# A change to a kernel

A Trainium2 kernel in raw Bass. Each change is traced through the code before it is run; then its result is given, and at the end why.

## The inputs

From the reference program:

~~~python
kernel_name = 'mk_gnn_resnorm_d2_gnn_r8_e57a64'
~~~

The reference program's inputs, by name, type and shape:

~~~text
x: float32 [12500, 64]
src: int32 [400000]
dst: int32 [400000]
L0_gnn_W1: float32 [128, 64]
L0_gnn_b1: float32 [64]
L0_gnn_W2: float32 [64, 64]
L0_gnn_b2: float32 [64]
L1_gnn_W: float32 [64, 256]
L1_gnn_att_src: float32 [1, 4, 64]
L1_gnn_att_dst: float32 [1, 4, 64]
L1_gnn_bias: float32 [64]
~~~

## The kernel

This version passes the check below. Parts that the changes do not touch are left out, as marked.

~~~python
import concourse.bass as bass
from concourse import mybir
from contextlib import ExitStack
N, E, D, H = 12500, 400000, 64, 4
P = 128
NB = -(-N // P)
LAST = N - (NB - 1) * P
TG = 8
GE = TG * P
GS = 8
TS = TG * GS
NT = E // P
NG = -(-E // GE)
NS = -(-NG // GS)
G = NS * GS
T = G * TG
EP = T * P
XW = D + 1 + H
UW = H * (D + 1)
YW = UW + H + 1
BIG = 2.0 ** 100
STEPS = G + NB - 1
PAST = GS + 3
BF = 3 * D
PADNODE = 1000000
NC = -(-NT // P)
RL = NT - (NC - 1) * P
NU = -(-NC // 4)
NCH = 7
BC = NB // NCH
LN_OPS = 7
EPS = 1e-5
def build(nc, x, src, dst, W1, b1, W2, b2, W, att_src, att_dst, bias, out, q_dram, x_dram, srcT_dram,
          dstT_dram, dst_dram):
    f32, i32, bf16 = mybir.dt.float32, mybir.dt.int32, mybir.dt.bfloat16
    ALU, ACT, AX = mybir.AluOpType, mybir.ActivationFunctionType, mybir.AxisListType
    ds = bass.ds
    ctx = ExitStack()
    with ctx:
        def sb(name, shape, dt=f32):
            return ctx.enter_context(nc.sbuf_tensor(name, shape, dt))
        def sem(name):
            return ctx.enter_context(nc.semaphore(name))
# ... lines 44 to 46 left out
        S = sb("S", [P, 4 * TG, P], bf16)
        ST = sb("ST", [P, TG, P], bf16)
        Y = sb("Y", [P, TG, YW])
# ... lines 50 to 56 left out
        edgeM = sb("edgeM", [P, 2 * TS, H])
# ... lines 58 to 60 left out
        identb = sb("identb", [P, P], bf16)
        iotaf = rowX[:, 0:P]
        iota = sb("iota", [P, P], bf16)
        blk = sb("blk", [P, NB])
        Bt = sb("Bt", [1, GS + G + 1], i32)
        rel = sb("rel", [P, TG], bf16)
        adst = sb("adst", [P, NB, H])
        adp = sb("adp", [P, NB, 3, H], bf16)
        Mx = sb("Mx", [P, NB, H])
        adx = sb("adx", [P, TG, H])
        zz = sb("zz", [P, 2, TG, H])
        lz = sb("lz", [P, 2, TG, H])
        dw = sb("dw", [P, TG, H])
        wb = sb("wb", [P, TG, H])
        nz = sb("nz", [P, 3, H])
        mnew = sb("mnew", [P, H])
        warm = sb("warm", [P, 2])
        dd = sb("dd", [P, 2, H])
        ee = sb("ee", [P, 2, H])
        Tm = sb("Tm", [P, H, D + 1])
# ... lines 81 to 99 left out
        pu = ctx.enter_context(nc.psum_tensor("pu", [P, 2 * 512], f32))
        ps = [ctx.enter_context(nc.psum_tensor(f"ps{i}", [P, 512], f32)) for i in range(6)]
# ... lines 102 to 104 left out
        acc = state[:, :].rearrange("p (b h d) -> p b h d", h=H, d=D + 1)
        g0 = big[:, 0:TS * BF].bitcast(bf16).rearrange("p (t k d) -> p t k d", k=3, d=D)
        g0r = big[:, 0:TS * BF].bitcast(bf16).rearrange("p (t d) -> p t d", d=BF)
        g1 = big[:, 0:2 * TS * XW].rearrange("p (t d) -> p t d", d=XW)
# ... lines 109 to 111 left out
        az2 = Yf[:, 2 * TG * D:3 * TG * D]
        h2 = Yf[:, 3 * TG * D:4 * TG * D]
        h2p = rowX[:, 0:3 * TG * D // 2].bitcast(bf16).rearrange("p (k c) -> p k c", k=3)
        h1T = rowA[:, 0:4 * P].rearrange("p (t e) -> p t e", e=P)
        Sf = S[:, 2 * TG:4 * TG, :].rearrange("p t n -> p (t n)").bitcast(f32).rearrange("p (t n) -> p t n", n=P)
# ... lines 117 to 123 left out
        s = {n: sem("s_" + n) for n in names}
        idx_in = [sem("idx_in0"), sem("idx_in1")]
        dst_in = [sem("dst_in0"), sem("dst_in1")]
        gath = [[sem(f"gath{l}{p}") for p in range(2)] for l in range(2)]
        row_in = sem("row_in")
        free_d = sem("free_d")
        gdone = sem("gdone")
        LAGS = [{"rel": 0, "S": 0, "stp0": 0, "stp1": 0, "sts0": 0, "sts1": 0, "z0": 0, "z1": 0, "az0": 0,
                 "az1": 0, "h0": 1, "h1": 1, "htp0": 1, "htp1": 1, "hts0": 1, "hts1": 1, "z2": 1, "az2": 1,
                 "h2": 2, "hi": 2, "rest": 2, "mid": 2, "lo": 2, "U": 3, "acc": 4},
                {"rel": 0, "S": 0, "stp0": 0, "stp1": 0, "sts0": 0, "sts1": 0, "ad": 1, "adx": 1, "zz": 1,
                 "lz": 1, "dw": 1, "w": 1, "sf0": 1, "sf1": 2, "y0": 2, "y1": 2, "U0": 2, "U1": 2, "nz": 3,
                 "nl": 3, "np": 3, "mnew": 3, "dd": 3, "e": 3, "mb": 3, "tm": 3, "old": 3, "acc": 3}]
        L = [{n: sem(f"l{l}_{n}") for n in LAGS[l]} for l in range(2)]
        class Turn:
            def __init__(self, eng, l, sn, r=0, b=0, tail=-1):
                self.eng, self.l, self.sn, self.r, self.b, self.tail = eng, l, sn, r, b, tail
                self.values = {}
            def has(self, lag):
                return lag > self.tail
            def after(self, stage, back):
                if back not in self.values:
                    value = self.sn + (PAST + 1 - back)
                    self.values[back] = value if isinstance(value, int) else self.eng.snap(value)
                self.eng.wait_ge(L[self.l][stage], self.values[back])
        class Past:
            def __init__(self, eng, name, n, top):
                self.eng, self.top = eng, top
                self.regs = [eng.alloc_register(f"{name}{j}") for j in range(n)]
                for x in self.regs:
                    eng.reg_mov(x, 0)
            def back(self, n):
                return self.eng.snap(self.regs[n - 1], min_val=0, max_val=self.top)
            def push(self, value):
                for a, b in zip(self.regs[::-1], self.regs[-2::-1]):
                    self.eng.reg_mov(a, b)
                self.eng.reg_mov(self.regs[0], value)
        def tails(eng, l, turn):
            for k in range(4 if l == 0 else 3):
                turn(Turn(eng, l, STEPS + k, tail=k))
        def prime(eng, l, names):
            for n in names.split():
                eng.sem_inc(L[l][n], PAST - LAGS[l][n])
        spl = sem("split")
        clean = sem("clean")
        dvs = sem("sg_chain")
        sgp, sgv = sem("sg_pe"), sem("sg_dve")
        lnv = sem("ln_dve")
# ... lines 172 to 179 left out
        def supers(eng, body):
            with eng.Fori(0, NS // 2) as q:
                body(q * 2, q, 0)
                body(q * 2 + 1, q, 1)
            if NS % 2:
                body(NS - 1, NS // 2, 0)
        def apart(eng):
            eng.sem_inc(idle, 1)
        def steps(eng, l, i, first, turn):
            apart(eng)
            with eng.Fori(0, GS) as r:
                g = i * GS + r
                b0 = eng.snap(first, min_val=0, max_val=NB - 1)
                b1 = eng.value_load(Bt[0:1, ds(g + (GS + 1), 1)], min_val=0, max_val=NB - 1)
                with eng.Fori(b0, b1 + 1) as b:
                    turn(Turn(eng, l, eng.snap(g + b), r, b))
                eng.reg_mov(first, b1)
        def first_block(eng, name):
            first = eng.alloc_register(name)
            eng.reg_mov(first, eng.value_load(Bt[0:1, GS:GS + 1], min_val=0, max_val=NB - 1))
            return first
        @block.sync
        def _(sp):
# ... lines 203 to 233 left out
            for l in range(2):
                def chunk(i, q, half):
                    sp.wait_ge(gdone, i + (l * NS + 1))
                    sp.dma_start(idx[:, half, :], srcT_dram[:, ds(i * TS, TS)]).then_inc(idx_in[half], 16)
                    sp.wait_ge(free_d, i + (l * NS + 1))
                    sp.dma_start(dstc[:, half, :], dstT_dram[:, ds(i * TS, TS)]).then_inc(dst_in[half], 16)
                    if l:
                        sp.wait_ge(sgv, i * 4 + 1)
                        for h in range(H):
                            sp.dma_start(rowD[h * GS:(h + 1) * GS, :],
                                         dst_dram[ds(i * (GS * GE), GS * GE)].rearrange("(g e) -> g e", g=GS)
                                         ).then_inc(row_in, 16)
# ... lines 246 to 248 left out
                if l == 0:
                    sp.wait_ge(tab1["v"], 2 * (NB // 2) + 1)
                    sp.dma_start(x_dram.rearrange("(b p) d -> p b d", p=P), x1).then_inc(x_out, 16)
            sp.wait_ge(L[1]["acc"], STEPS + PAST)
            for h in range(H):
                sp.dma_start(wf[(h % 2) * D:(h % 2 + 1) * D, h // 2, :], W[:, h * D:(h + 1) * D]
# ... lines 255 to 262 left out
        def _(pool):
            nc.gpsimd.iota(iotaf[:, :], [[1, P]], base=0, channel_multiplier=0,
                           allow_small_or_imprecise_dtypes=True).then_inc(s["cst"], 1)
            nc.gpsimd.iota(blk[:, :], [[P, NB]], base=0, channel_multiplier=0,
                           allow_small_or_imprecise_dtypes=True).then_inc(s["cst"], 1)
            nc.gpsimd.memset(ident[:, :], 0.0).then_inc(s["idn"], 1)
            pool.wait_ge(s["idn"], 1)
            nc.gpsimd.affine_select(out=ident[:, :], in_=ident[:, :], compare_op=ALU.not_equal, fill=1.0,
                                    base=0, pattern=[[-1, P]], channel_multiplier=1).then_inc(s["idn"], 1)
            for l in range(2):
# ... lines 273 to 278 left out
                def gathers(i, q, half):
                    n = q + 1 + (0 if l == 0 else (NS - NS // 2 if half == 0 else NS // 2))
                    pool.wait_ge(idx_in[half], n * 16)
                    gone = pool.value_load(Bt[0:1, ds(i * GS, 1)], min_val=0, max_val=NB - 1)
                    pool.wait_ge(L[l]["y1" if l else "z1"], i * GS + gone + (PAST - GS))
                    apart(pool)
                    for t in range(TS):
                        o = (g1 if l else g0r)[:, half * TS + t, :]
                        nc.gpsimd.indirect_dma_start(
                            o, None, x_dram if l else q_dram,
                            bass.IndirectOffsetOnAxis(ap=idx[:, half, t:t + 1], axis=0)
                        ).then_inc(gath[l][half], 16)
                supers(pool, gathers)
        @block.vector
        def _(dve):
            v = nc.vector
            count = [0]
            def link(ins):
                count[0] += 1
                ins.then_inc(vch, 1)
                dve.wait_ge(vch, count[0])
# ... lines 300 to 333 left out
            link(v.tensor_copy(b2p[:, 1, :], b2r[:, 1, :]))
            v.tensor_tensor(b2p[:, 2, :], b2r[:, 1, :], b2p[:, 1, :], ALU.subtract).then_inc(s["b2"], 1)
            dve.wait_ge(s["cst"], 2)
            dve.wait_ge(s["idn"], 2)
            link(v.tensor_copy(iota[:, :], iotaf[:, :]))
            v.tensor_copy(identb[:, :], ident[:, :]).then_inc(s["idb"], 1)
            with dve.Fori(0, NB // 2) as k:
                dve.wait_ge(tab0["m"], k + 1)
# ... lines 342 to 344 left out
                def part(n):
                    return pq[:, ds(k * 2, 2), n, :]
                def split(n, ins):
                    ins.then_inc(spl, 1)
                    dve.wait_ge(spl, k * 3 + n)
                split(1, v.tensor_copy(part(0), pv))
                split(2, v.tensor_tensor(res, pv, part(0), ALU.subtract))
                split(3, v.tensor_copy(part(1), res))
                v.tensor_tensor(part(2), res, part(1), ALU.subtract).then_inc(tab0["v"], 1)
            def hv(ap, h):
                return ap[:, h * 4:(h + 1) * 4, :]
            def onehot(k, half, buf):
                k.after("S", 1)
                v.tensor_scalar(rel[:, :], dstc[:, half, ds(k.r * TG, TG)], blk[:, ds(k.b, 1)], None,
                                ALU.subtract).then_inc(L[k.l]["rel"], 1)
                k.after("rel", 0)
                v.tensor_tensor(S[:, ds(buf, TG), :], iota[:, :].unsqueeze(1).to_broadcast([P, TG, P]),
                                rel[:, :].unsqueeze(2).to_broadcast([P, TG, P]),
                                ALU.is_equal).then_inc(L[k.l]["S"], 1)
            blocks = Past(dve, "block", 4, NB - 1)
            def turn0(half):
                m = L[0]
                def turn(k):
                    if k.has(4):
                        b = blocks.back(4 - max(k.tail, 0))
                        k.after("U", 4)
                        k.after("acc", 5)
                        v.tensor_tensor(x0[:, ds(b, 1), :], x0[:, ds(b, 1), :],
                                        ps[6][:, 0:D].unsqueeze(1), ALU.add).then_inc(m["acc"], 1)
                    if k.has(0):
                        onehot(k, half, (k.sn % 4) * TG)
                    if k.has(2):
                        k.after("az2", 2)
                        if k.tail >= 0:
                            k.after("lo", 3)
                        v.tensor_tensor(h2, ps[7][:, :], az2, ALU.max).then_inc(m["h2"], 1)
                    if k.has(1):
                        for h in range(2):
                            k.after(f"az{h}", 1)
                            v.tensor_tensor(hv(h1, h), ps[4 + h][:, 0:256].rearrange("p (t d) -> p t d", d=D),
                                            hv(az1, h), ALU.max).then_inc(m[f"h{h}"], 1)
                    if k.has(2):
                        k.after("hi", 2)
                        v.tensor_tensor(h2, h2, h2p[:, 0, :], ALU.subtract).then_inc(m["rest"], 1)
                        k.after("mid", 2)
                        v.tensor_tensor(h2p[:, 2, :], h2, h2p[:, 1, :], ALU.subtract).then_inc(m["lo"], 1)
                    if k.has(0):
                        blocks.push(k.b)
                return turn
            first0 = first_block(dve, "first0")
            def steps0(i, q, half):
                dve.wait_ge(dst_in[half], (q + 1) * 16)
                steps(dve, 0, i, first0, turn0(half))
                dve.sem_inc(free_d, 1)
            prime(dve, 0, "rel S h0 h1 h2 rest lo acc")
            dve.sem_inc(free_d, 2)
            for n in (2, 3, 4, 5, 6, 7):
# ... lines 402 to 407 left out
            tails(dve, 0, turn0(0))
            dve.wait_ge(L[0]["acc"], STEPS + PAST)
            link(v.memset(x1[:, :, D:D + 1], 1.0))
            def norm(first, y, o):
                base = first
                with dve.Fori(0, NCH) as c:
# ... lines 414 to 417 left out
                    def lk(ins):
                        k[0] += 1
                        ins.then_inc(lnv, 1)
                        dve.wait_ge(lnv, c * LN_OPS + (base * NCH * LN_OPS + k[0]))
# ... lines 422 to 425 left out
                    lk(v.tensor_reduce(vv, ln_t, AX.X, ALU.add))
                    v.tensor_scalar(vv, vv, 1.0 / D, EPS, ALU.mult, ALU.add).then_inc(lna, 1)
                    dve.wait_ge(lna, c * 2 + (base * 2 * NCH + 2))
                    apart(dve)
# ... lines 430 to 432 left out
            with dve.Fori(0, NB // 2) as k:
# ... lines 434 to 436 left out
                pv = ps[5][:, 0:4 * H].rearrange("p (b c) -> p b c", b=2)
                v.tensor_copy(x1[:, ds(k * 2, 2), D + 1:XW], pv[:, :, 0:H]).then_inc(tab1["v"], 1)
                v.tensor_copy(adst[:, ds(k * 2, 2), :], pv[:, :, H:2 * H]).then_inc(tab1["v"], 1)
            dve.wait_ge(tab1["v"], 2 * (NB // 2) + 1)
            link(v.tensor_copy(adp[:, :, 0, :], adst[:, :, :]))
            link(v.tensor_tensor(Mx[:, :, :], adst[:, :, :], adp[:, :, 0, :], ALU.subtract))
            link(v.tensor_copy(adp[:, :, 1, :], Mx[:, :, :]))
            link(v.tensor_tensor(adp[:, :, 2, :], Mx[:, :, :], adp[:, :, 1, :], ALU.subtract))
            link(v.tensor_tensor(Mx[:, :, :], x1[:, :, D + 1:XW], adst[:, :, :], ALU.add))
            link(v.scalar_tensor_tensor(Mx[:, :, :], Mx[:, :, :], 0.2, Mx[:, :, :], ALU.mult, ALU.max))
            for h in range(H):
                link(v.tensor_copy(acc[:, :, h, :], x1[:, :, 0:D + 1]))
            link(v.memset(S[:, :, :], 0.0))
            link(v.memset(rowR[:, 0:1], -BIG))
            link(v.memset(rowR[:, GE:GE + 1], -BIG))
            link(v.memset(ps[2][:, :], 0.0))
            link(v.memset(ps[6][:, :], 0.0))
            link(v.memset(ps[7][:, :], 0.0))
            link(v.memset(Y[:, :, :], 0.0))
            link(v.memset(mnew[:, :], 0.0))
            link(v.memset(warm[:, :], 0.0))
            link(v.memset(wb[:, :, :], 0.0))
            prime(dve, 1, "rel S adx zz lz dw y0 y1 nz nl np mnew dd old acc")
            dve.sem_inc(clean, 1)
            def maxima(i, q, half):
                def lk(n, ins):
                    ins.then_inc(dvs, 1)
                    dve.wait_ge(dvs, i * 8 + n)
                dve.wait_ge(row_in, i * (16 * H) + 16 * H)
                lk(1, v.tensor_tensor(rowR[:, 1:GE], rowD[:, 1:GE], rowD[:, 0:GE - 1], ALU.not_equal))
                lk(2, v.tensor_scalar(rowR[:, 1:GE], rowR[:, 1:GE], -BIG, None, ALU.mult))
                dve.wait_ge(gath[1][half], q * (16 * TS) + 16 * TS)
                dve.sem_inc(gdone, 1)
                gt = g1[:, half * TS:(half + 1) * TS, D + 1:XW].rearrange("p (g j) h -> p j h g", j=TG)
                for h in range(H):
                    a = v.tensor_copy(edgeA[:, :, h * GS:(h + 1) * GS], gt[:, :, h, :])
                a.then_inc(sgv, 1)
                dve.wait_ge(sgp, i * 2 + 1)
                for h in range(2):
                    lk(3 + h, v.tensor_tensor_scan(rowF[:, h * 512:h * 512 + 512],
                                                   rowR[:, h * 512:h * 512 + 512], ps[3 + h][0:32, :],
                                                   -BIG if h == 0 else rowF[:, 511:512], ALU.add, ALU.max))
                rowM = rowD[:, :].bitcast(f32)
                v.tensor_tensor_scan(rowM[:, ::-1], rowR[:, 1:GE + 1][:, ::-1], rowF[:, ::-1],
                                     -BIG, ALU.add, ALU.max).then_inc(sgv, 1)
                dve.wait_ge(sgv, i * 4 + 3)
                v.tensor_scalar(rowF[0:GS, :], rowR[0:GS, 1:GE + 1], -1.0, None, ALU.is_lt).then_inc(sgv, 1)
                dve.wait_ge(sgp, i * 2 + 2)
                own = ds(half * TS, TS)
                pm = ps[5][:, 0:TG * 32].rearrange("p (j h g) -> p j h g", j=TG, h=H)
                for h in range(H):
                    a = v.tensor_copy(edgeM[:, own, h].rearrange("p (g j) -> p j g", j=TG), pm[:, :, h, :])
                lk(5, a)
                fl = ps[5][:, 256:256 + TG * GS].rearrange("p (j g) -> p j g", j=TG)
                lk(6, v.tensor_copy(edgeE[:, own, H].rearrange("p (g j) -> p j g", j=TG), fl))
                lk(7, v.tensor_tensor(edgeE[:, own, 0:H], edgeM[:, own, :],
                                      edgeE[:, own, H:H + 1].to_broadcast([P, TS, H]), ALU.mult))
                lk(8, v.tensor_scalar(edgeE[:, own, H].rearrange("p (g j) -> p j g", j=TG), fl, BIG, None,
                                      ALU.mult))
                dve.sem_inc(sgv, 1)
            tiles = Past(dve, "tile", 2, 2 * TS - TG)
            blocks1 = Past(dve, "blk", 3, NB - 1)
            def weigh(k, h, at):
                k.after(f"U{h}", 3)
                rows = slice(h * 4, h * 4 + 4)
                v.tensor_tensor(Y[:, rows, 0:UW].rearrange("p t (h d) -> p t h d", h=H),
                                g1[:, ds(at + h * 4, 4), 0:D + 1].unsqueeze(2).to_broadcast([P, 4, H, D + 1]),
                                wb[:, rows, :].unsqueeze(3).to_broadcast([P, 4, H, D + 1]),
                                ALU.mult).then_inc(L[1][f"y{h}"], 1)
            def turn1(half):
                m = L[1]
                def turn(k):
                    t = max(k.tail, 0)
                    if k.has(2):
                        at = tiles.back(2 - t)
                        k.after("w", 2)
                        weigh(k, 0, at)
                    if k.has(0):
                        k.after("sf1", 2)
                        onehot(k, half, (k.sn % 2) * TG)
                    if k.has(3):
                        b = blocks1.back(3 - t)
                        mb = Mx[:, ds(b, 1), :]
                        bank = ((k.sn + 1) % 2) * 512 + UW
                        k.after("U1", 3)
                        k.after("mb", 4)
                        v.tensor_tensor(nz[:, 0:1, :], pu[:, ds(bank, H)].unsqueeze(1), adst[:, ds(b, 1), :],
                                        ALU.add).then_inc(m["nz"], 1)
                        k.after("nz", 3)
                        v.scalar_tensor_tensor(nz[:, 1, :], nz[:, 0, :], 0.2, nz[:, 0, :], ALU.mult, ALU.max
                                               ).then_inc(m["nl"], 1)
                        k.after("nl", 3)
                        v.scalar_tensor_tensor(nz[:, 2, :], pu[:, ds(bank + H, 1)].to_broadcast([P, H]), -BIG,
                                               nz[:, 1, :], ALU.add, ALU.add).then_inc(m["np"], 1)
                        k.after("np", 3)
                        v.tensor_tensor(mnew[:, :].unsqueeze(1), nz[:, 2:3, :], mb, ALU.max
                                        ).then_inc(m["mnew"], 1)
                        k.after("mnew", 3)
                        v.tensor_tensor(dd[:, 0:1, :], mb, mnew[:, :].unsqueeze(1), ALU.subtract)
                        v.tensor_tensor(dd[:, 1, :], nz[:, 2, :], mnew[:, :], ALU.subtract).then_inc(m["dd"], 1)
                    if k.has(2):
                        weigh(k, 1, at)
                    if k.has(3):
                        ab = acc[:, ds(b, 1), :, :].rearrange("p b h d -> p (b h) d")
                        k.after("e", 3)
                        v.tensor_tensor(ab, ab, ee[:, 0, :].unsqueeze(2).to_broadcast([P, H, D + 1]), ALU.mult
                                        ).then_inc(m["old"], 1)
                        k.after("old", 3)
                        k.after("tm", 3)
                        v.tensor_tensor(ab, ab, Tm[:, :, :], ALU.add).then_inc(m["acc"], 1)
                    if k.has(1):
                        at = tiles.back(1)
                        k.after("ad", 1)
                        v.tensor_reduce(adx[:, :, :],
                                        ps[2][:, 0:TG * 3 * H].rearrange("p (t k h) -> p t h k", k=3, h=H),
                                        AX.X, ALU.add).then_inc(m["adx"], 1)
                        k.after("adx", 1)
                        v.tensor_tensor(zz[:, 0], g1[:, ds(at, TG), D + 1:XW], adx[:, :, :], ALU.add)
                        v.tensor_tensor(zz[:, 1], edgeM[:, ds(at, TG), :], adx[:, :, :], ALU.add
                                        ).then_inc(m["zz"], 1)
                        zf = zz[:, :, :, :].rearrange("p a t h -> p (a t h)")
                        k.after("zz", 1)
                        v.scalar_tensor_tensor(lz[:, :, :, :].rearrange("p a t h -> p (a t h)"), zf, 0.2, zf,
                                               ALU.mult, ALU.max).then_inc(m["lz"], 1)
                        k.after("lz", 1)
                        v.tensor_tensor(dw[:, :, :], lz[:, 0], lz[:, 1], ALU.subtract).then_inc(m["dw"], 1)
                    if k.has(0):
                        tiles.push(k.r * TG + half * TS)
                        blocks1.push(k.b)
                return turn
            first1 = first_block(dve, "first1")
            def steps1(i, q, half):
                maxima(i, q, half)
                dve.wait_ge(dst_in[half], (q + 1 + (NS - NS // 2 if half == 0 else NS // 2)) * 16)
                steps(dve, 1, i, first1, turn1(half))
                dve.sem_inc(free_d, 1)
            supers(dve, steps1)
            tails(dve, 1, turn1(0))
            dve.wait_ge(L[1]["acc"], STEPS + PAST)
            link(v.tensor_scalar(Mx[:, :, :], acc[:, :, :, D], 1e-16, None, ALU.add))
            link(v.reciprocal(Mx[:, :, :], Mx[:, :, :]))
            link(v.tensor_scalar(Mx[:, :, :], Mx[:, :, :], 1.0 / H, None, ALU.mult))
            link(v.memset(ones[:, :], 1.0))
            o2 = Y[:, 0:2, 0:H * D].rearrange("p t (h d) -> p t h d", h=H)
            with dve.Fori(0, NB // 2) as k:
# ... lines 582 to 588 left out
                v.tensor_tensor(x1[:, ds(k * 2, 2), 0:D], x1[:, ds(k * 2, 2), 0:D],
                                ps[6][:, 0:2 * D].rearrange("p (b d) -> p b d", b=2), ALU.add).then_inc(fin["v"], 1)
            dve.wait_ge(fin["v"], NB // 2 + 1)
            norm(1, lambda c: x1[:, ds(c * BC, BC), 0:D], lambda c: x1[:, ds(c * BC, BC), 0:D])
        @block.tensor
        def _(pe):
# ... lines 595 to 608 left out
            with pe.Fori(0, NB // 2) as k:
                pe.wait_ge(tab0["st"], k + 1)
                for j in range(2):
                    last = t_.transpose(ps[4][0:D + 1, j * P:j * P + P], st2[:, j, :], ident[:, :])
                last.then_inc(tab0["tp"], 1)
                pe.wait_ge(tab0["tc"], k + 1)
                pe.wait_ge(tab0["v"], k + 1)
                for j in range(2):
                    last = t_.matmul(ps[5][:, j * 2 * D:(j + 1) * 2 * D], stT[:, j, :], w1[:, :],
                                     start=True, stop=True)
                last.then_inc(tab0["m"], 1)
            pe.wait_ge(s["bt"], 2)
            def transposes(k, buf):
                k.after("S", 0)
                for h in range(2):
                    k.after(f"sts{h}", 1)
                    o = ps[h][:, 0:2 * P].bitcast(bf16)
                    for t in range(4):
                        last = t_.transpose(o[:, t * P:t * P + P], S[:, ds(buf + (h * 4 + t), 1), :]
                                            .rearrange("p a n -> p (a n)"), identb[:, :])
                    last.then_inc(L[k.l][f"stp{h}"], 1)
            def turn0(half):
                m = L[0]
                def turn(k):
                    if k.has(0):
                        transposes(k, (k.sn % 4) * TG)
                    if k.has(3):
                        buf = ((k.sn + 1) % 4) * TG
                        k.after("lo", 3)
                        k.after("acc", 4)
                        for t in range(TG):
                            for j in range(3):
                                last = t_.matmul(ps[6][:, 0:D],
                                                 S[:, ds(buf + t, 1), :].rearrange("p a n -> p (a n)"),
                                                 h2p[:, j, t * D:t * D + D], start=(t + j == 0),
                                                 stop=(t == TG - 1 and j == 2))
                        last.then_inc(m["U"], 1)
                    if k.has(1):
                        for h in range(2):
                            k.after(f"h{h}", 1)
                            k.after(f"hts{h}", 2)
                            for j in range(2):
                                last = t_.transpose(ps[2 + h][:, j * P:j * P + P],
                                                    h1[:, h * 4 + 2 * j:h * 4 + 2 * j + 2, :]
                                                    .rearrange("p t d -> p (t d)"), ident[:, :])
                            last.then_inc(m[f"htp{h}"], 1)
                    if k.has(0):
                        for h in range(2):
                            k.after(f"sts{h}", 0)
                            for j in range(3):
                                t_.matmul(ps[4 + h][:, 0:256], identb[:, :],
                                          g0[:, ds(k.r * TG + (half * TS + 4 * h), 4), j, :], start=(j == 0),
                                          stop=False, skip_group_check=True)
                            for t in range(4):
                                for j in range(3):
                                    last = t_.matmul(ps[4 + h][:, t * D:t * D + D], ST[:, h * 4 + t, :],
                                                     pq[:, ds(k.b, 1), j, 0:D], start=False,
                                                     stop=(t == 3 and j == 2), skip_group_check=True)
                            last.then_inc(m[f"z{h}"], 1)
                    if k.has(1):
                        k.after("h2", 2)
                        t_.matmul(ps[7][:, :], onesb[:, :], b2q[:, :], start=True, stop=False,
                                  skip_group_check=True)
                        for j in range(4):
                            if j % 2 == 0:
                                k.after(f"hts{j // 2}", 1)
                            last = t_.matmul(ps[7][:, j * P:j * P + P], h1T[:, j, :], w2d[:, :], start=False,
                                             stop=(j == 3), skip_group_check=True)
                        last.then_inc(m["z2"], 1)
                return turn
            first0 = first_block(pe, "pe_first0")
            def steps0(i, q, half):
                pe.wait_ge(gath[0][half], q * (16 * TS) + 16 * TS)
                pe.sem_inc(gdone, 1)
                steps(pe, 0, i, first0, turn0(half))
# ... lines 684 to 701 left out
            def turns(i):
                pe.wait_ge(sgv, i * 4 + 2)
                apart(pe)
                for j in range(TG):
                    last = t_.transpose(ps[3 + j // 4][0:32, (j % 4) * P:(j % 4) * P + P], edgeA[:, j, :], ident[:, :])
                last.then_inc(sgp, 1)
                rowM = rowD[:, :].bitcast(f32)
                pe.wait_ge(sgv, i * 4 + 4)
                apart(pe)
                for j in range(TG):
                    t_.transpose(ps[5][:, j * 32:j * 32 + 32], rowM[:, j * P:(j + 1) * P], ident[0:32, 0:32])
                for j in range(TG):
                    last = t_.transpose(ps[5][:, 256 + j * GS:256 + j * GS + GS],
                                        rowF[0:GS, j * P:(j + 1) * P], ident[0:GS, 0:GS])
                last.then_inc(sgp, 1)
            def sums(k, h):
                k.after(f"sf{h}", 2)
                k.after(f"y{h}", 2)
                for t in range(h * 4, h * 4 + 4):
                    last = t_.matmul(pu[:, ds((k.sn % 2) * 512, YW)], Sf[:, t, :], Y[:, t, :], start=(t == 0),
                                     stop=(t == 7))
                last.then_inc(L[1][f"U{h}"], 1)
            def turn(k):
                if k.has(1):
                    k.after("adx", 2)
                    for h in range(2):
                        k.after(f"sts{h}", 1)
                        for t in range(h * 4, h * 4 + 4):
                            last = t_.matmul(ps[2][:, t * 3 * H:(t + 1) * 3 * H], ST[:, t, :],
                                             adp[:, ds(pe_blocks.back(1), 1), :, :]
                                             .rearrange("p b k h -> p (b k h)"), start=True, stop=True)
                    last.then_inc(L[1]["ad"], 1)
                if k.has(2):
                    k.after("acc", 4)
                    sums(k, 0)
                if k.has(0):
                    transposes(k, (k.sn % 2) * TG)
                if k.has(2):
                    sums(k, 1)
                if k.has(0):
                    pe_blocks.push(k.b)
            pe_blocks = Past(pe, "pe_block", 1, NB - 1)
            first1 = first_block(pe, "pe_first1")
            def steps1(i, q, half):
                turns(i)
                steps(pe, 1, i, first1, turn)
            prime(pe, 1, "stp0 stp1 ad U0 U1")
            pe.wait_ge(clean, 2)
            supers(pe, steps1)
            tails(pe, 1, turn)
            pe.wait_ge(s["wf"], 16 * (H + 1))
            with pe.Fori(0, NB // 2) as k:
                pe.wait_ge(fin["st"], k + 1)
                for j in range(2):
                    for u in range(2):
                        last = t_.transpose(ps[4][:, (j * 2 + u) * P:(j * 2 + u + 1) * P],
                                            Y[:, j, u * P:u * P + P], ident[:, :])
                last.then_inc(fin["tp"], 1)
# ... lines 760 to 768 left out
        def _(act):
# ... lines 770 to 781 left out
            for k, table in enumerate((srcT, dstT)):
                for q in range(NU):
                    act.wait_ge(s["rt"], k * NU + q + 1)
                    n = min(4 * P, NT - q * 4 * P)
                    a_.copy(table[:, q * 4 * P:q * 4 * P + n], ps[(k * NU + q) % 2][:, 0:n]).then_inc(s["rc"], 1)
            def copied(m, rows):
                with act.Fori(0, NB // 2) as k:
                    act.wait_ge(m["tp"], k + 1)
                    a_.copy(stT[0:rows, :, :], ps[4][0:rows, 0:2 * P].rearrange("p (a b) -> p a b", a=2)
                            ).then_inc(m["tc"], 1)
            copied(tab0, D + 1)
            act.wait_ge(s["bt"], 2)
            def to_sbuf(k):
                for h in range(2):
                    k.after(f"stp{h}", 0)
                    a_.copy(ST[:, h * 4:h * 4 + 4, :],
                            ps[h][:, 0:2 * P].bitcast(bf16).rearrange("p (t n) -> p t n", t=4)
                            ).then_inc(L[k.l][f"sts{h}"], 1)
            def turn0(k):
                m = L[0]
                if k.has(0):
                    to_sbuf(k)
                if k.has(2):
                    k.after("U", 3)
                    k.after("h2", 2)
                    a_.copy(h2p[:, 0, :], h2).then_inc(m["hi"], 1)
                if k.has(1):
                    for h in range(2):
                        k.after(f"htp{h}", 1)
                        a_.copy(h1T[:, h * 2:h * 2 + 2, :], ps[2 + h][:, 0:2 * P].rearrange("p (t n) -> p t n", t=2)
                                ).then_inc(m[f"hts{h}"], 1)
                if k.has(2):
                    k.after("rest", 2)
                    a_.copy(h2p[:, 1, :], h2).then_inc(m["mid"], 1)
                if k.has(0):
                    for h in range(2):
                        k.after(f"z{h}", 0)
                        a_.mul(az1[:, h * 4:h * 4 + 4, :],
                               ps[4 + h][:, 0:256].rearrange("p (t d) -> p t d", d=D), 0.01
                               ).then_inc(m[f"az{h}"], 1)
                if k.has(1):
                    k.after("z2", 1)
                    a_.mul(az2, ps[7][:, :], 0.01).then_inc(m["az2"], 1)
            first0 = first_block(act, "act_first0")
            def steps0(i, q, half):
                steps(act, 0, i, first0, turn0)
# ... lines 828 to 831 left out
            def roots(base):
                with act.Fori(0, NCH) as c:
                    act.wait_ge(lna, c * 2 + (base * 2 * NCH + 1))
                    vv = var[:, ds(c * BC, BC)]
                    a_.activation(vv, vv, ACT.Sqrt).then_inc(lna, 1)
            roots(0)
            copied(tab1, D)
            act_tiles = Past(act, "act_tile", 2, 2 * TS - TG)
            act_blocks = Past(act, "act_block", 3, NB - 1)
            def ends(k, h, back):
                k.after(f"U{h}", back + 1)
                at = act_tiles.back(back - max(k.tail, 0))
                a_.copy(Y[:, h * 4:h * 4 + 4, UW:YW], edgeE[:, ds(at + h * 4, 4), :])
                a_.copy(Sf[:, h * 4:h * 4 + 4, :], S[:, ds(((k.sn + back) % 2) * TG + 4 * h, 4), :]
                        ).then_inc(L[1][f"sf{h}"], 1)
            def turn1(half):
                m = L[1]
                def turn(k):
                    if k.has(2):
                        ends(k, 1, 2)
                    if k.has(3):
                        k.after("dd", 3)
                        a_.activation(ee[:, :, :], dd[:, :, :], ACT.Exp).then_inc(m["e"], 1)
                        b = act_blocks.back(3 - max(k.tail, 0))
                        a_.copy(Mx[:, ds(b, 1), :], mnew[:, :].unsqueeze(1)).then_inc(m["mb"], 1)
                        k.after("e", 3)
                        for h in range(H):
                            a = a_.activation(Tm[:, h, :], pu[:, ds(((k.sn + 1) % 2) * 512 + h * (D + 1), D + 1)],
                                              ACT.Copy, scale=ee[:, 1, h:h + 1])
                        a.then_inc(m["tm"], 1)
                    if k.has(1):
                        ends(k, 0, 1)
                    if k.has(0):
                        to_sbuf(k)
                    if k.has(1):
                        k.after("dw", 1)
                        a_.activation(wb[:, :, :], dw[:, :, :], ACT.Exp).then_inc(m["w"], 1)
                    if k.has(0):
                        act_tiles.push(k.r * TG + half * TS)
                        act_blocks.push(k.b)
                return turn
            first1 = first_block(act, "act_first1")
            def steps1(i, q, half):
                a_.activation(warm[:, 1:2], warm[:, 0:1], ACT.Exp)
                steps(act, 1, i, first1, turn1(half))
            prime(act, 1, "sts0 sts1 w sf0 sf1 e mb tm")
            act.wait_ge(clean, 2)
            act.wait_ge(sgv, 5)
            supers(act, steps1)
            tails(act, 1, turn1(0))
            with act.Fori(0, NB // 2) as k:
                act.wait_ge(fin["tp"], k + 1)
                a_.copy(Sf[:, 0:4, :], ps[4][:, :].rearrange("p (t n) -> p t n", t=4)).then_inc(fin["tc"], 1)
            roots(1)
_IN = ["x", "src", "dst", "L0_gnn_W1", "L0_gnn_b1", "L0_gnn_W2", "L0_gnn_b2", "L1_gnn_W", "L1_gnn_att_src",
       "L1_gnn_att_dst", "L1_gnn_bias"]
def kernel(**inputs):
# ... lines 889 to 895 left out
    for name in _IN:
        a = _np.ascontiguousarray(inputs[name])
        arrays["in_" + name] = a
        args.append(nc.dram_tensor("in_" + name, a.shape, _mybir.dt.from_np(a.dtype), kind="ExternalInput").ap())
    args.append(nc.dram_tensor("out_0", (N, D), f32, kind="ExternalOutput").ap())
    for name, shape, dt in (("q_dram", (NB * P, BF), _mybir.dt.bfloat16), ("x_dram", (NB * P, XW), f32),
                            ("srcT_dram", (P, T), i32), ("dstT_dram", (P, T), f32), ("dst_dram", (EP,), i32)):
        args.append(nc.dram_tensor(name, shape, dt, kind="Internal").ap())
# ... lines 904 to 907 left out
~~~

## The check

Each version is built for the chip and then run in the instruction-level simulator with its race detector on. The run must end, and the outputs must be finite and agree with the reference within bounds. A version can fail by a data race, a semaphore race, a deadlock, NaN or inf, wrong values, a read of memory that it has not written, or a refusal by the build. The simulator fills memory that was never written with NaN and refuses most reads of bytes that still belong to an earlier tile.

## Change 1, to the kernel above

~~~diff
--- before.py
+++ after.py
@@ -130,10 +130,10 @@
         gdone = sem("gdone")
         LAGS = [{"rel": 0, "S": 0, "stp0": 0, "stp1": 0, "sts0": 0, "sts1": 0, "z0": 0, "z1": 0, "az0": 0,
                  "az1": 0, "h0": 1, "h1": 1, "htp0": 1, "htp1": 1, "hts0": 1, "hts1": 1, "z2": 1, "az2": 1,
-                 "h2": 2, "hi": 2, "rest": 2, "mid": 2, "lo": 2, "U": 3, "acc": 4},
-                {"rel": 0, "S": 0, "stp0": 0, "stp1": 0, "sts0": 0, "sts1": 0, "ad": 1, "adx": 1, "zz": 1,
+                 "h2": 2, "hi": 2, "rest": 2, "mid": 2, "lo": 3, "U": 3, "acc": 4},
+                {"rel": 0, "S": 0, "stp0": 0, "stp1": 0, "sts0": 0, "sts1": 0, "ad": 0, "adx": 1, "zz": 1,
                  "lz": 1, "dw": 1, "w": 1, "sf0": 1, "sf1": 2, "y0": 2, "y1": 2, "U0": 2, "U1": 2, "nz": 3,
-                 "nl": 3, "np": 3, "mnew": 3, "dd": 3, "e": 3, "mb": 3, "tm": 3, "old": 3, "acc": 3}]
+                 "nl": 3, "np": 3, "mnew": 3, "dd": 3, "e": 3, "mb": 3, "tm": 3, "old": 3, "acc": 4}]
         L = [{n: sem(f"l{l}_{n}") for n in LAGS[l]} for l in range(2)]
         class Turn:
             def __init__(self, eng, l, sn, r=0, b=0, tail=-1):
@@ -159,7 +159,7 @@
                     self.eng.reg_mov(a, b)
                 self.eng.reg_mov(self.regs[0], value)
         def tails(eng, l, turn):
-            for k in range(4 if l == 0 else 3):
+            for k in range(4):
                 turn(Turn(eng, l, STEPS + k, tail=k))
         def prime(eng, l, names):
             for n in names.split():
@@ -371,23 +371,23 @@
                         k.after("acc", 5)
                         v.tensor_tensor(x0[:, ds(b, 1), :], x0[:, ds(b, 1), :],
                                         ps[6][:, 0:D].unsqueeze(1), ALU.add).then_inc(m["acc"], 1)
+                    if k.has(3):
+                        k.after("mid", 3)
+                        v.tensor_tensor(h2p[:, 2, :], h2, h2p[:, 1, :], ALU.subtract).then_inc(m["lo"], 1)
                     if k.has(0):
                         onehot(k, half, (k.sn % 4) * TG)
-                    if k.has(2):
-                        k.after("az2", 2)
-                        if k.tail >= 0:
-                            k.after("lo", 3)
-                        v.tensor_tensor(h2, ps[7][:, :], az2, ALU.max).then_inc(m["h2"], 1)
+                    elif k.has(3):
+                        k.after("lo", 3)
                     if k.has(1):
                         for h in range(2):
                             k.after(f"az{h}", 1)
                             v.tensor_tensor(hv(h1, h), ps[4 + h][:, 0:256].rearrange("p (t d) -> p t d", d=D),
                                             hv(az1, h), ALU.max).then_inc(m[f"h{h}"], 1)
                     if k.has(2):
+                        k.after("az2", 2)
+                        v.tensor_tensor(h2, ps[7][:, :], az2, ALU.max).then_inc(m["h2"], 1)
                         k.after("hi", 2)
                         v.tensor_tensor(h2, h2, h2p[:, 0, :], ALU.subtract).then_inc(m["rest"], 1)
-                        k.after("mid", 2)
-                        v.tensor_tensor(h2p[:, 2, :], h2, h2p[:, 1, :], ALU.subtract).then_inc(m["lo"], 1)
                     if k.has(0):
                         blocks.push(k.b)
                 return turn
@@ -456,6 +456,7 @@
             link(v.memset(mnew[:, :], 0.0))
             link(v.memset(warm[:, :], 0.0))
             link(v.memset(wb[:, :, :], 0.0))
+            link(v.memset(Tm[:, :, :], 0.0))
             prime(dve, 1, "rel S adx zz lz dw y0 y1 nz nl np mnew dd old acc")
             dve.sem_inc(clean, 1)
             def maxima(i, q, half):
@@ -495,7 +496,7 @@
                                       ALU.mult))
                 dve.sem_inc(sgv, 1)
             tiles = Past(dve, "tile", 2, 2 * TS - TG)
-            blocks1 = Past(dve, "blk", 3, NB - 1)
+            blocks1 = Past(dve, "blk", 4, NB - 1)
             def weigh(k, h, at):
                 k.after(f"U{h}", 3)
                 rows = slice(h * 4, h * 4 + 4)
@@ -511,6 +512,26 @@
                         at = tiles.back(2 - t)
                         k.after("w", 2)
                         weigh(k, 0, at)
+                    if k.has(4):
+                        ab = acc[:, ds(blocks1.back(4 - t), 1), :, :].rearrange("p b h d -> p (b h) d")
+                        k.after("tm", 4)
+                        v.tensor_tensor(ab, ab, Tm[:, :, :], ALU.add).then_inc(m["acc"], 1)
+                    if k.has(1):
+                        here = tiles.back(1)
+                        k.after("ad", 1)
+                        v.tensor_reduce(adx[:, :, :],
+                                        ps[2][:, 0:TG * 3 * H].rearrange("p (t k h) -> p t h k", k=3, h=H),
+                                        AX.X, ALU.add).then_inc(m["adx"], 1)
+                        k.after("adx", 1)
+                        v.tensor_tensor(zz[:, 0], g1[:, ds(here, TG), D + 1:XW], adx[:, :, :], ALU.add)
+                        v.tensor_tensor(zz[:, 1], edgeM[:, ds(here, TG), :], adx[:, :, :], ALU.add
+                                        ).then_inc(m["zz"], 1)
+                        zf = zz[:, :, :, :].rearrange("p a t h -> p (a t h)")
+                        k.after("zz", 1)
+                        v.scalar_tensor_tensor(lz[:, :, :, :].rearrange("p a t h -> p (a t h)"), zf, 0.2, zf,
+                                               ALU.mult, ALU.max).then_inc(m["lz"], 1)
+                        k.after("lz", 1)
+                        v.tensor_tensor(dw[:, :, :], lz[:, 0], lz[:, 1], ALU.subtract).then_inc(m["dw"], 1)
                     if k.has(0):
                         k.after("sf1", 2)
                         onehot(k, half, (k.sn % 2) * TG)
@@ -541,25 +562,6 @@
                         k.after("e", 3)
                         v.tensor_tensor(ab, ab, ee[:, 0, :].unsqueeze(2).to_broadcast([P, H, D + 1]), ALU.mult
                                         ).then_inc(m["old"], 1)
-                        k.after("old", 3)
-                        k.after("tm", 3)
-                        v.tensor_tensor(ab, ab, Tm[:, :, :], ALU.add).then_inc(m["acc"], 1)
-                    if k.has(1):
-                        at = tiles.back(1)
-                        k.after("ad", 1)
-                        v.tensor_reduce(adx[:, :, :],
-                                        ps[2][:, 0:TG * 3 * H].rearrange("p (t k h) -> p t h k", k=3, h=H),
-                                        AX.X, ALU.add).then_inc(m["adx"], 1)
-                        k.after("adx", 1)
-                        v.tensor_tensor(zz[:, 0], g1[:, ds(at, TG), D + 1:XW], adx[:, :, :], ALU.add)
-                        v.tensor_tensor(zz[:, 1], edgeM[:, ds(at, TG), :], adx[:, :, :], ALU.add
-                                        ).then_inc(m["zz"], 1)
-                        zf = zz[:, :, :, :].rearrange("p a t h -> p (a t h)")
-                        k.after("zz", 1)
-                        v.scalar_tensor_tensor(lz[:, :, :, :].rearrange("p a t h -> p (a t h)"), zf, 0.2, zf,
-                                               ALU.mult, ALU.max).then_inc(m["lz"], 1)
-                        k.after("lz", 1)
-                        v.tensor_tensor(dw[:, :, :], lz[:, 0], lz[:, 1], ALU.subtract).then_inc(m["dw"], 1)
                     if k.has(0):
                         tiles.push(k.r * TG + half * TS)
                         blocks1.push(k.b)
@@ -620,29 +622,29 @@
             pe.wait_ge(s["bt"], 2)
             def transposes(k, buf):
                 k.after("S", 0)
+                hot = S[:, ds(buf, TG), :]
                 for h in range(2):
                     k.after(f"sts{h}", 1)
                     o = ps[h][:, 0:2 * P].bitcast(bf16)
                     for t in range(4):
-                        last = t_.transpose(o[:, t * P:t * P + P], S[:, ds(buf + (h * 4 + t), 1), :]
-                                            .rearrange("p a n -> p (a n)"), identb[:, :])
+                        last = t_.transpose(o[:, t * P:t * P + P], hot[:, h * 4 + t, :], identb[:, :])
                     last.then_inc(L[k.l][f"stp{h}"], 1)
             def turn0(half):
                 m = L[0]
                 def turn(k):
-                    if k.has(0):
-                        transposes(k, (k.sn % 4) * TG)
                     if k.has(3):
                         buf = ((k.sn + 1) % 4) * TG
+                        hot = S[:, ds(buf, TG), :]
                         k.after("lo", 3)
-                        k.after("acc", 4)
                         for t in range(TG):
                             for j in range(3):
                                 last = t_.matmul(ps[6][:, 0:D],
-                                                 S[:, ds(buf + t, 1), :].rearrange("p a n -> p (a n)"),
+                                                 hot[:, t, :],
                                                  h2p[:, j, t * D:t * D + D], start=(t + j == 0),
                                                  stop=(t == TG - 1 and j == 2))
                         last.then_inc(m["U"], 1)
+                    if k.has(0):
+                        transposes(k, (k.sn % 4) * TG)
                     if k.has(1):
                         for h in range(2):
                             k.after(f"h{h}", 1)
@@ -722,25 +724,22 @@
                                      stop=(t == 7))
                 last.then_inc(L[1][f"U{h}"], 1)
             def turn(k):
-                if k.has(1):
-                    k.after("adx", 2)
-                    for h in range(2):
-                        k.after(f"sts{h}", 1)
-                        for t in range(h * 4, h * 4 + 4):
-                            last = t_.matmul(ps[2][:, t * 3 * H:(t + 1) * 3 * H], ST[:, t, :],
-                                             adp[:, ds(pe_blocks.back(1), 1), :, :]
-                                             .rearrange("p b k h -> p (b k h)"), start=True, stop=True)
-                    last.then_inc(L[1]["ad"], 1)
                 if k.has(2):
-                    k.after("acc", 4)
+                    k.after("tm", 4)
                     sums(k, 0)
                 if k.has(0):
                     transposes(k, (k.sn % 2) * TG)
+                if k.has(0):
+                    dests = adp[:, ds(k.b, 1), :, :].rearrange("p b k h -> p (b k h)")
+                    k.after("adx", 1)
+                    for h in range(2):
+                        k.after(f"sts{h}", 0)
+                        for t in range(h * 4, h * 4 + 4):
+                            last = t_.matmul(ps[2][:, t * 3 * H:(t + 1) * 3 * H], ST[:, t, :], dests,
+                                             start=True, stop=True)
+                    last.then_inc(L[1]["ad"], 1)
                 if k.has(2):
                     sums(k, 1)
-                if k.has(0):
-                    pe_blocks.push(k.b)
-            pe_blocks = Past(pe, "pe_block", 1, NB - 1)
             first1 = first_block(pe, "pe_first1")
             def steps1(i, q, half):
                 turns(i)
@@ -849,23 +848,24 @@
                 def turn(k):
                     if k.has(2):
                         ends(k, 1, 2)
+                    if k.has(1):
+                        ends(k, 0, 1)
                     if k.has(3):
                         k.after("dd", 3)
                         a_.activation(ee[:, :, :], dd[:, :, :], ACT.Exp).then_inc(m["e"], 1)
                         b = act_blocks.back(3 - max(k.tail, 0))
                         a_.copy(Mx[:, ds(b, 1), :], mnew[:, :].unsqueeze(1)).then_inc(m["mb"], 1)
-                        k.after("e", 3)
+                    if k.has(0):
+                        to_sbuf(k)
+                    if k.has(1):
+                        k.after("y1", 2)
+                        a_.activation(wb[:, :, :], dw[:, :, :], ACT.Exp).then_inc(m["w"], 1)
+                    if k.has(3):
+                        k.after("old", 3)
                         for h in range(H):
                             a = a_.activation(Tm[:, h, :], pu[:, ds(((k.sn + 1) % 2) * 512 + h * (D + 1), D + 1)],
                                               ACT.Copy, scale=ee[:, 1, h:h + 1])
                         a.then_inc(m["tm"], 1)
-                    if k.has(1):
-                        ends(k, 0, 1)
-                    if k.has(0):
-                        to_sbuf(k)
-                    if k.has(1):
-                        k.after("dw", 1)
-                        a_.activation(wb[:, :, :], dw[:, :, :], ACT.Exp).then_inc(m["w"], 1)
                     if k.has(0):
                         act_tiles.push(k.r * TG + half * TS)
                         act_blocks.push(k.b)
~~~

### Trace

1. Hunks in order.
- `LAGS`: layer 0 "lo" goes 2→3; layer 1 "ad" 1→0 and "acc" 3→4.
- `tails`: four tail turns in both layers.
- DVE layer 0: "lo" (`h2p[:, 2, :]`) moves to the next turn, ahead of `onehot`; the `h2` max moves below the `h1` max.
- DVE setup: `memset(Tm)`. `blocks1` grows to 4 registers.
- DVE layer 1: the `Tm` add goes to `has(4)`; the adx/zz/lz/dw block moves before `onehot`.
- PE layer 0: U goes before `transposes`, and "acc" 4 is dropped; `hot` slices S.
- PE layer 1: "ad" runs in its own turn on ps[2]; `sums` waits "tm" 4; `pe_blocks` is gone.
- ACT layer 1: `ends(k, 0, 1)` moves earlier; `wb` waits "y1" 2; `Tm` waits "old" 3 and moves last.

2. Semaphore arithmetic. PAST = 11. `after(stage, back)` waits for sn + 12 − back. A stage of lag λ is primed with 11 − λ, so the wait means that tile sn − back is finished, in turn sn − back + λ. A stage ends at 11 − λ + STEPS + λ = STEPS + 11.
- "lo": primed 8; at turn 0 PE's `k.after("lo", 3)` needs 9, that is, DVE's turn-0 increment.
- "mid" 3 at turn 0 needs 9, and its prime is 9.
- Layer 1 "acc" is primed 7 and gets STEPS + 4 increments because `tails` now runs k = 0..3. The final `wait_ge(L[1]["acc"], STEPS + PAST)` is met exactly.
- "ad" is primed 11; DVE's "ad" 1 at turn 0 needs 11.

3. Layer 0, middle turn sn = 10. DVE waits "U" 4 (tile 6) and "acc" 5, adds ps[6], waits "mid" 3 (tile 7), and writes `h2p[:, 2, :]`. Can PE still be reading that plane for tile 6? "U" 4 closes it. Is `h2` for tile 7 settled? ACT's mid waited "rest" 2, so "mid" carries that.

Next `onehot` writes S buffer 10 % 4 = 2, last used by tile 6, whose U is finished. Then `h2` is overwritten. DVE's own lo reader sits ahead of it, with the "rel" wait between. ACT's readers of tile 7 ended by "mid" 3.

4. PE dropped `k.after("acc", 4)`. Does U of tile 7 write ps[6] while DVE reads tile 6's sum? DVE issues the acc add before lo in the same turn. The Trainium skill (PSUM) calls the VectorE queue strict FIFO, and an engine-attached increment marks completion. U waits lo 3, so the add has read the bank. No collision on ps[6].

5. ACT against the moved lo. `hi` of turn 10 overwrites `h2p[:, 0, :]` after "U" 3, which is U of tile 7, itself after lo of tile 7. `mid` follows `hi`, so lo has finished reading plane 1 as well.

Cycle check for turn 10: DVE lo needs only ACT turn 9 and PE turn 9; U needs lo; transposes need S; ACT `to_sbuf` needs transposes; `h1` needs az of turn 9; `h2` needs az2 of turn 9; `hi` needs U and h2; rest needs hi; htp needs h1; z2 needs h2 and hts; mid needs rest. All edges run forward.

6. Layer 0 ends. Tail 0: `elif k.has(3)` waits "lo" 3 before `h2` is rewritten, replacing the old tail wait. Tail 2: lo of tile STEPS−1 waits "mid" 3, incremented at tail 1. Tail 3: only `has(4)` runs, with `blocks.back(1)`. Counts agree.

7. Layer 0 turn 0: lo now reads `h2` and `h2p[:, 1, :]` before this loop writes them. The old U already read all `h2p` planes at turn 0, ahead of `hi`, so those were filled. `h2` itself was formerly written first. Who fills `Yf[:, 3*TG*D:4*TG*D]`? The setup after `for n in (2, 3, 4, 5, 6, 7):` is left out. `az2`, the neighbouring slice of the same buffer, had to be filled there, since `h2`'s max reads it at turn 0; whether the fill covers all of Y stays open. A finite value would be harmless where S is zero; a NaN would not be.

8. Layer 1 accumulator, turn sn = 10. DVE waits "tm" 4 (tile 6, ACT turn 9), adds `Tm` into block `blocks1.back(4)`. Was tile 6's "old" scaling finished? ACT's tm waits "old" 3, so yes. Later in the turn tile 7's scaling multiplies `ab`, perhaps of the same block. Order is add 6, scale 7, then add 7: the right recurrence. Between the add and the scale lies `k.after("e", 3)`, reached through dd, which DVE finishes after the add. At tail 3, `back(4 - 3)` names tile STEPS−1. At turn 0 `Tm` is the new memset's zero, and ACT starts after "clean" 2.

9. `Tm` and `ee`. ACT rewrites `Tm` in turn 10 after "old" 3; DVE's add of the old `Tm` is ahead of old in the queue. `ee[:, 1]` as scale: the dropped "e" 3 is implied, because old itself waited "e" 3. The next `ee` write waits dd of a later DVE turn, after old.

10. pu banks. PE `sums` at turn 10 writes bank 0, tile 8; tile 6 used it. Readers: ACT tm of turn 9, awaited by "tm" 4, and DVE nz and np of turn 9, which precede dd, e, old and tm. At turn 10 DVE and ACT read bank (10 + 1) % 2 = 1. `sums` of turn 11 writes bank 1 after "tm" of turn 10. Banks stay apart.

11. ps[2]. PE "ad" at turn 10 writes tile 10 after "adx" 1, DVE's turn-10 read of tile 9. DVE's read waited "ad" 1, PE's turn 9. At turn 0 it reads the memset zeros. `ST` is ready by "sts" 0; ACT's next overwrite waits the next stp, later in PE's order. `dests` uses `k.b` of the same turn and is read only under `has(0)`.

12. `wb` waits "y1" 2 instead of "dw" 1. In DVE's order dw of tile 9 now precedes `weigh(k, 1, at)`, so y1 covers both the input and the last read of the old `wb`. `dw` is rewritten in turn 10 after "w" 2 at the head of the turn. `here` leaves `at` intact for the second weigh. At tail 0 both `has(1)` and `has(2)` hold, so y1 does arrive.

13. Cycles in layer 1, turn 10: DVE y0, acc and adx need turn 9; ACT `ends(k, 1, 2)` needs U1 of turn 9 and feeds `onehot` by "sf1" 2; PE sums 0 needs y0 and "tm" of turn 9; `ends(k, 0, 1)` needs U0 of turn 10; dd needs U1 and mb of turn 9; e, stp, sts, ad, y1, w, old, tm follow. No wait points back. S buffer reuse is held by "sf1" 2, behind sf0 and `to_sbuf` of turn 9 on ACT.

14. `hot[:, t, :]` takes an ordinary integer index of a slice; PE still gets a [128, 128] bf16 operand in SBUF. The gather guard on "y1" still follows zz of the same tile.

15. Weighing: every removed wait is implied or replaced by another, and all counts close. The riskiest new access in the printed lines is the ps[6] write without "acc" 4, closed by `k.after("lo", 3)` behind DVE's add. What remains open is the turn-0 read of `h2`, resting on left-out setup. The forecast is a pass.

Verdict before the run: it passes the check (chance of passing: 86 in 100).

### Result

The version passed the check.

## Why change 1 passed

A near version read memory that it had not written, or went out of bounds:

~~~text
RuntimeError: Attempt to read data for sbuf tensor Tm (id: 38) accessed memory that's uninitialized
~~~

From that version to this one:

~~~diff
--- before.py
+++ after.py
@@ -457,4 +457,5 @@
             link(v.memset(warm[:, :], 0.0))
             link(v.memset(wb[:, :, :], 0.0))
+            link(v.memset(Tm[:, :, :], 0.0))
             prime(dve, 1, "rel S adx zz lz dw y0 y1 nz nl np mnew dd old acc")
             dve.sem_inc(clean, 1)
~~~

The place where the near version breaks is the delayed `Tm` add. In the passing kernel `k.after("tm", 3)` stood before it. "tm" is primed 11 − 3 = 8, and that wait needs 9 at turn 0, so ACT's turn-0 write of `Tm` came first.

Now the add stands under `k.has(4)` with `k.after("tm", 4)`. In a main turn `tail` is −1, so the add also runs at turn 0. There the wait needs 0 + 12 − 4 = 8, which priming alone meets. ACT's own turn-0 write comes later, since it waits "old" 3 from that same DVE turn. The first add therefore reads `Tm` before any turn has written it.

`link(v.memset(Tm[:, :, :], 0.0))` supplies those bytes, and `link` waits for its completion. `blocks1` starts at 0, so the first add puts zero into block 0. From turn 1 the wait needs 9, which takes a real increment from ACT.

The near version differs by that line alone, and its message names `Tm` as uninitialized. The rule, from code and message: a wait that priming alone meets lets the first read through but writes no data. On a chip, stale bytes would likely enter block 0 of `acc` without the line (not run).

The trace in hindsight. The forecast was right. Step 8 decided it: "At turn 0 `Tm` is the new memset's zero", the line the near version lacks. It did not work out that the primed 8 meets the turn-0 wait. Step 15 ranked the ps[6] write as riskiest, while the near run points to `Tm`. Step 7 rested on left-out setup for the turn-0 read of `h2`; the pass settles that doubt for the simulator. Step 2's "mid" prime of 9 also rests on left-out ACT lines.

To carry over. When a consumer in a primed software pipeline moves to a later turn, compute its wait at turn 0: if the priming alone meets it, check that every buffer it then reads has been filled beforehand.
